# A change to a kernel

A Trainium2 kernel in raw Bass for eight cores. Each change is traced through the code before it is run; then its result is given, and at the end why.

## The inputs

From the reference program:

~~~python
kernel_name = 'mk_seq_postln_d1_jaxref_1024_95b335'
~~~

The reference program's inputs, by name, type and shape, before any split over the cores:

~~~text
L0_attn_x: float32 [2, 8192, 1024]
L0_attn_W_in: float32 [1024, 1024]
L0_attn_b_in: float32 [1024]
L0_attn_log_A: float32 [16, 64]
L0_attn_B_p: float32 [16, 64]
L0_attn_C_p: float32 [16, 64]
L0_attn_W_out: float32 [1024, 1024]
L0_attn_b_out: float32 [1024]
L0_attn_gamma: float32 [1024]
L0_attn_beta: float32 [1024]
L0_ffn_W_fc: float32 [4096, 1024]
L0_ffn_b_fc: float32 [4096]
L0_ffn_A_fc: float32 [16, 1024]
L0_ffn_B_fc: float32 [4096, 16]
L0_ffn_W_proj: float32 [1024, 4096]
L0_ffn_b_proj: float32 [1024]
L0_ffn_A_proj: float32 [16, 4096]
L0_ffn_B_proj: float32 [1024, 16]
~~~

## The kernel

This version passes the check below. Parts that the changes do not touch are left out, as marked.

~~~python
import contextlib
import numpy as np
import ml_dtypes
import concourse.bass as bass
import concourse.mybir as mybir
from concourse.bass_utils import run_bass_kernel_spmd
F32 = mybir.dt.float32
BF16 = mybir.dt.bfloat16
AF = mybir.ActivationFunctionType
ALU = mybir.AluOpType
AX = mybir.AxisListType.X
NCORES = 8
B, S, D = 2, 8192, 1024
TPC = B * S // NCORES
HALO = 512
NCH = D // 128
TT = 512
NT = TPC // TT
NB = TPC // 128
FF = 4096
NFCH = FF // 128
EPS = 1e-5
MAGIC = float(np.float32(1.5 * 2.0 ** 23))
C_BIN, C_LOGA, C_BP, C_CP = 0, 8, 16, 24
FCORD = [2, 6, 3, 7, 0, 4, 1, 5]
GPOS = {q: p for p, q in enumerate(FCORD)}
def gslot(m):
# ... lines 28 to 33 stand in the diff
    dt = lambda n, shp, dty, kind: nc.dram_tensor(n, shp, dty, kind=kind).ap()
    xTt = dt("xTt", [NT + 1, 128, 4096], F32, "ExternalInput")
    xtok = dt("xtok", [NB, 128, D], F32, "ExternalInput")
    winE = dt("winE", [128, 8, D], F32, "ExternalInput")
    woutT = dt("woutT", [128, 8, D], F32, "ExternalInput")
    wfcQ = dt("wfcQ", [8, 128, 4096], F32, "ExternalInput")
    wpjP = dt("wpjP", [8, 128, 4096], F32, "ExternalInput")
    afc4 = dt("afc4", [128, D], F32, "ExternalInput")
    bfc4 = dt("bfc4", [128, 2 * D], F32, "ExternalInput")
    apj4 = dt("apj4", [128, D], F32, "ExternalInput")
    bpj4 = dt("bpj4", [128, 2 * D], F32, "ExternalInput")
    cvec = dt("cvec", [128, 65], F32, "ExternalInput")
    bout = dt("bout", [1, D], F32, "ExternalInput")
    gam = dt("gam", [1, D], F32, "ExternalInput")
    bet = dt("bet", [1, D], F32, "ExternalInput")
    bpj = dt("bpj", [1, D], F32, "ExternalInput")
    identf = dt("identf", [128, 128], F32, "ExternalInput")
    identb = dt("identb", [128, 128], BF16, "ExternalInput")
    onesb = dt("onesb", [128, 128], BF16, "ExternalInput")
    yout = dt("yout", [TPC, D], F32, "ExternalOutput")
    aspill = dt("aspill", [NB, 128, D], F32, "Internal")
    es = contextlib.ExitStack()
    with es:
        sb = lambda n, shp, dty: es.enter_context(nc.sbuf_tensor(n, shp, dty))
        sm = lambda n: es.enter_context(nc.semaphore(n))
        addr = lambda h: nc.lookup_mloc(h).addr
        gat = lambda n, shp, dty, h, off=0: nc.alloc_sbuf_tensor_at(n, shp, dty, offset=addr(h) + off)
        wfc = [sb(f"wfc{i}", [128, 2, 8, 512], BF16) for i in range(4)]
        wpj = [sb(f"wpj{i}", [128, 2, 4, D], BF16) for i in range(4)]
        ybuf = [sb(f"ybuf{i}", [128, NCH, TT], BF16) for i in range(NT)]
        G = sb("G", [128, NFCH, TT], BF16)
        lnr = [sb(f"lnr{i}", [128, D], F32) for i in range(4)]
        srb = sb("srb", [128, 2, TT], F32)
        la = sb("la", [128, 2 * D], BF16)
# ... lines 68 to 74 left out
        smx = sb("smx", [128, 2], F32)
        sscal = sb("sscal", [128, 4], F32)
        carry = sb("carry", [128, 8], F32)
        nhalf = sb("nhalf", [128, 1], F32)
        mag = sb("mag", [128, 1], F32)
        veps = sb("veps", [128, 1], F32)
        st6 = sb("st6", [128, 2, 6], F32)
        mv1 = sb("mv1", [128, NB, 2], F32)
        sum2 = sb("sum2", [128, NB], F32)
        nmu2 = sb("nmu2", [128, NB], F32)
        ssq2 = sb("ssq2", [128, NB], F32)
        mv3 = sb("mv3", [128, NB, 2], F32)
        rs1 = sb("rs1", [128, NB], F32)
        rs2 = sb("rs2", [128, NB], F32)
        nb2 = sb("nb2", [128, NB], F32)
        rs3 = sb("rs3", [128, NB], F32)
        rawq = [gat(f"rawq{q}", [128, 4096], F32, wfc[q]) for q in range(4)]
# ... lines 92 to 99 stand in the diff
              gat("xr2", [128, NCH, TT], BF16, G)]
        gbc = gat("gbc", [128, D], F32, wpj[3])
        bbc = gat("bbc", [128, D], F32, wpj[3], 4096)
        bsp = gat("bsp", [128, D], BF16, wpj[3], 8192)
        idf = gat("idf", [128, 128], F32, wpj[3], 10240)
        onb = gat("onb", [128, 128], BF16, wpj[3], 10752)
# ... lines 106 to 112 stand in the diff
        fb = lambda n: pF[:, 512 * (n % 3):512 * (n % 3) + 512]
        pT = pF[:, 1536:2048].bitcast(BF16)
        pM = [pF[:, 1024:1152], pO[0][:, 0:128]]
        pH = lambda i: pF[:, 1024 * (i % 2):1024 * (i % 2) + 1024]
        opair = lambda *key: pO[O_IDX[key] % 2]
        d_const = sm("d_const")
        d_bout = sm("d_bout")
        d_idb = sm("d_idb")
        d_gb = sm("d_gb")
        d_x = [sm("d_x0"), sm("d_x1"), sm("d_x2")]
        d_win = [sm(f"d_win{i}") for i in range(4)]
        d_wout = sm("d_wout")
        d_lb = sm("d_lb")
# ... lines 126 to 138 stand in the diff
        c_nh = sm("c_nh")
        c_la = sm("c_la")
        f_full = sm("f_full")
        f_free = sm("f_free")
        o_full = sm("o_full")
        o_free = sm("o_free")
        k_full = sm("k_full")
        k_free = sm("k_free")
        h_full = sm("h_full")
        h_free = sm("h_free")
        t_full = sm("t_full")
        t_free = sm("t_free")
        s_scan = sm("s_scan")
        s_carry = sm("s_carry")
        s_yc = sm("s_yc")
        s_amax = sm("s_amax")
        s_mx = sm("s_mx")
        s_mxt = sm("s_mxt")
        s_scal = sm("s_scal")
# ... lines 158 to 164 left out
        l_pw2 = sm("l_pw2")
        l_rs1 = sm("l_rs1")
        l_t = sm("l_t")
        l_mu2 = sm("l_mu2")
        l_sq2 = sm("l_sq2")
        l_rs2 = sm("l_rs2")
        l_zb = sm("l_zb")
        e_a = sm("e_a")
        e_st = sm("e_st")
        e_mv = sm("e_mv")
        e_ve = sm("e_ve")
        e_z = sm("e_z")
        e_rs = sm("e_rs")
        e_out = sm("e_out")
        col = lambda base, c: sv[:, base + c:base + c + 1]
        WG = 8 * (NT + 1)
        fcg = lambda t, p: WG + 32 * t + p
        XSLOT = [1, 0, 2, 1, 0]
        C_BFC, C_HM = 32, 64
        qdst = lambda q: wfc[q % 4][:, q // 4, :, :]
        OCT = {0: (0, 0), 1: (1, 0), 2: (2, 0), 3: (0, 1), 4: (1, 1), 5: (2, 1), 6: (3, 0), 7: (3, 1)}
        pdst = lambda i: wpj[OCT[i // 4][0]][:, OCT[i // 4][1], i % 4, :]
        def praw(i):
# ... lines 188 to 196 stand in the diff
                fold_no[(q, k)] = len(fold_no)
        with nc.Block() as block:
            @block.sync
            def _(q):
                q.dma_start(out=sv[:], in_=cvec).then_inc(d_const, 16)
                q.wait_ge(c_nh, 1)
                for p in (0, 32, 64):
                    q.dma_start(out=lnr[0][p:p + 1, :], in_=bout).then_inc(d_bout, 16)
                q.dma_start(out=idb[:], in_=identb).then_inc(d_idb, 16)
                q.dma_start(out=onb[:], in_=onesb).then_inc(d_idb, 16)
                q.dma_start(out=idf[:], in_=identf).then_inc(d_idb, 16)
                def load_q(n):
                    q.dma_start(out=rawq[n][:], in_=wfcQ[n]).then_inc(d_q[n], 16)
                def load_x(b):
                    if b >= 4:
                        q.wait_ge(d_sp[b % 4], 16 * (b // 4))
                        q.wait_ge(l_zb, b - 3)
                    q.dma_start(out=lnr[b % 4][:], in_=xtok[b]).then_inc(d_xb[b % 4], 16)
                def spill(b):
                    q.wait_ge(o_free, O_IDX[("W", b)] + 1)
                    q.dma_start(out=aspill[b], in_=lnr[b % 4][:]).then_inc(d_sp[b % 4], 16)
                def load_p(n):
                    o, s = PORD[n]
                    if n == 0:
                        q.wait_ge(k_free, fold_no[(6, 7)] + 1)
                    elif n == 1:
                        q.wait_ge(k_free, fold_no[(7, 7)] + 1)
                    elif n == 7:
                        q.wait_ge(o_full, O_IDX[("W", 15)] + 1)
                    else:
# ... lines 227 to 247 stand in the diff
                q.wait_ge(s_carry, WG)
                q.wait_ge(s_yc, 32)
                q.dma_start(out=araw[:], in_=afc4).then_inc(d_la, 16)
                spill(0)
                spill(1)
# ... lines 253 to 306 stand in the diff
                    x = xr[XSLOT[n + 1]]
                    g.dma_start(out=x[:].rearrange("p c n -> p (c n)"), in_=xTt[n + 1]).then_inc(d_x[XSLOT[n + 1]], 16)
                load_tile(-1)
                for i in range(4):
                    g.dma_start(out=win[:, 2 * i:2 * i + 2, :, :].rearrange("p e c n -> p e (c n)"),
                                in_=winE[:, 2 * i:2 * i + 2, :]).then_inc(d_win[i], 16)
                g.memset(nhalf[:], -0.5)
                g.memset(lnr[0][:], 0.0).then_inc(c_nh, 1)
                load_tile(0)
                load_tile(1)
                g.wait_ge(d_bout, 48)
                g.memset(bsp[96:128, :], 0.0)
                g.drain()
                g.tensor_copy(bt[:], lnr[0][:])
                g.drain()
                g.tensor_copy(bsp[0:32, :], lnr[0][0:32, :])
                g.drain()
                g.tensor_tensor(lnr[0][:], lnr[0][:], bt[:], ALU.subtract)
                g.drain()
                g.tensor_copy(bsp[32:64, :], lnr[0][32:64, :])
                g.drain()
                g.tensor_copy(bt[64:96, :], lnr[0][64:96, :])
                g.drain()
                g.tensor_tensor(bsp[64:96, :], lnr[0][64:96, :], bt[64:96, :], ALU.subtract).then_inc(c_bsp, 1)
# ... lines 331 to 353 stand in the diff
                    g.wait_ge(l_pw2, b + 1)
                    g.tensor_tensor(nb2[:, b:b + 1], nmu2[:, b:b + 1], rs2[:, b:b + 1], ALU.mult).then_inc(l_rs2, 1)
                def rstd3(b):
                    g.wait_ge(e_mv, b + 1)
                    if b:
                        g.wait_ge(e_rs, b)
                    else:
                        g.wait_ge(l_pw2, NB)
                    g.tensor_scalar(veps[:], mv3[:, b, 1:2], EPS, None, ALU.add).then_inc(e_ve, 1)
                    g.wait_ge(e_ve, b + 1)
                    g.tensor_tensor(rs3[:, b:b + 1], veps[:], nhalf[:], ALU.pow).then_inc(e_rs, 1)
# ... lines 365 to 376 stand in the diff
                        g.wait_ge(k_full, 64)
# ... lines 378 to 385 stand in the diff
                    g.tensor_tensor(a[:], a[:], bpb[:], ALU.add).then_inc(e_a, 1)
                    if b >= 1:
                        rstd3(b - 1)
                rstd3(NB - 1)
            @block.tensor
            def _(t):
                def w_in(n):
                    xs = xr[XSLOT[n + 1]]
                    t.wait_ge(d_x[XSLOT[n + 1]], 16 if n < 2 else 32)
                    for e in range(NCH):
                        k0 = 8 * (n + 1) + e
                        if n < 0 and e % 2 == 0:
                            t.wait_ge(d_win[e // 2], 16)
                        if k0 >= 3:
                            t.wait_ge(f_free, k0 - 2)
                        for k in range(NCH):
                            mm = t.matmul(fb(k0), win[:, e, k, :], xs[:, k, :],
                                          start=(k == 0), stop=(k == NCH - 1))
                        mm.then_inc(f_full, 1)
                def o_wait(*key):
                    n = O_IDX[key]
# ... lines 407 to 430 stand in the diff
                        t.wait_ge(t_free, b)
                    for c in range(NCH):
                        mm = t.transpose(pT[:, 128 * c:128 * c + 128], zbf[:, b % 2, 128 * c:128 * c + 128], idb[:])
                    mm.then_inc(t_full, 1)
                def maxima(w):
                    t.wait_ge(s_mx, w + 1)
                    if w == 0:
                        t.wait_ge(f_free, WG)
# ... lines 439 to 447 stand in the diff
                        t.matmul(fb(n), la[:, c:c + 128], lb[:, 512 * (q % 4):512 * (q % 4) + 512],
                                 start=True, stop=True).then_inc(k_full, 1)
                def fold_pj(i):
                    if i == 0:
                        t.wait_ge(f_free, fcg(1, 0))
                    if i == 1:
                        t.wait_ge(t_free, NB)
                    if i >= 2:
                        t.wait_ge(h_free, i - 1)
                    for h in range(2):
                        c = D * (i // 16) + 512 * h
                        mm = t.matmul(pH(i)[:, 512 * h:512 * h + 512], la[:, 128 * (i % 16):128 * (i % 16) + 128],
                                      lb[:, c:c + 512], start=True, stop=True)
                    mm.then_inc(h_full, 1)
                def fc(tt, pos):
                    q = FCORD[pos]
                    if tt == 0:
                        t.wait_ge(k_free, 64)
                    if pos == 0:
                        t.wait_ge(t_free, 4 * tt + 4)
                    for mm_ in range(4):
                        n = fcg(tt, 4 * pos + mm_)
                        if tt == 1 and pos == 0 and mm_ < 3:
                            t.wait_ge(h_free, 32)
                        else:
                            t.wait_ge(f_free, n - 2)
                        for k in range(NCH):
                            mm = t.matmul(fb(n), qdst(q)[:, k, 128 * mm_:128 * mm_ + 128], ybuf[tt][:, k, :],
                                          start=(k == 0), stop=(k == NCH - 1))
                        mm.then_inc(f_full, 1)
                def proj_mm(b, h, m, first, last):
                    return t.matmul(opair("R", b)[:, 512 * h:512 * h + 512],
                                    G[:, gslot(m), 128 * (b % 4):128 * (b % 4) + 128],
                                    pdst(m)[:, 512 * h:512 * h + 512], start=first, stop=last)
                def proj(b):
                    o_wait("R", b)
                    for n in range(NFCH):
                        m = 4 * FCORD[n // 4] + n % 4
                        if b % 4 == 0:
                            t.wait_ge(f_free, fcg(b // 4, n + 1))
                        for h in range(2):
                            mm = proj_mm(b, h, m, n == 0, n == NFCH - 1)
                    mm.then_inc(o_full, 1)
                for n in range(-1, NT):
                    w_in(n)
                w_out(0)
                w_out(1)
# ... lines 495 to 522 stand in the diff
                fold_pj(1)
                o_wait("R", 0)
                o_wait("R", 1)
                for m in range(NFCH):
                    t.wait_ge(h_free, m + 1)
                    for b in range(2):
                        for h in range(2):
                            mm = proj_mm(b, h, m, m == 0, m == NFCH - 1)
                        if m == NFCH - 1:
                            mm.then_inc(o_full, 1)
                    if m + 2 < NFCH:
                        fold_pj(m + 2)
                proj(2)
                proj(3)
                for tt in range(1, NT):
                    for p in range(8):
                        fc(tt, p)
# ... lines 540 to 542 left out
            def _(s):
# ... lines 544 to 550 left out
                def evac_u(n):
                    e = n % 8
                    s.wait_ge(f_full, n + 1)
                    if n >= 4:
                        s.wait_ge(s_scan, n - 3)
                    s.activation(ub[:, n % 4, :], fb(n), AF.Identity, bias=cbb[:, e:e + 1],
                                 scale=cb[:, e:e + 1]).then_inc(f_free, 1)
                def y_cast(n):
                    s.wait_ge(s_scan, n + 1)
                    s.activation(ybuf[n // 8 - 1][:, n % 8, :], srb[:, n % 2, :], AF.Identity).then_inc(s_yc, 1)
                def z_square(b):
                    s.wait_ge(l_mu2, b + 1)
                    if b >= 2:
                        s.wait_ge(t_full, b - 1)
                    s.activation(zbf[:, b % 2, :], lnr[b % 4][:], AF.Square, bias=nmu2[:, b:b + 1],
                                 accum_out=ssq2[:, b:b + 1]).then_inc(l_sq2, 1)
                def z_cast(b):
                    s.wait_ge(l_rs2, b + 1)
                    if b >= 2:
                        s.wait_ge(t_full, b - 1)
                    s.activation(zbf[:, b % 2, :], lnr[b % 4][:], AF.Identity, scale=rs2[:, b:b + 1],
                                 bias=nb2[:, b:b + 1]).then_inc(l_zb, 1)
                def z_t(b):
                    s.wait_ge(t_full, b + 1)
                    s.activation(ybuf[b // 4][:, :, 128 * (b % 4):128 * (b % 4) + 128],
                                 pT.rearrange("p (c n) -> p c n", c=NCH), AF.Identity).then_inc(t_free, 1)
                def pass1_fc(q):
                    for j in range(4):
                        v = rawq[q][:, 1024 * j:1024 * j + 1024]
                        s.activation(v, v, AF.Identity, scale=sscal[:, 0:1], bias=mag[:]).then_inc(s_p1, 1)
                def pass1_pj(i):
# ... lines 582 to 591 stand in the diff
                    q = FCORD[p // 4]
                    m = 4 * q + p % 4
                    s.wait_ge(f_full, n + 1)
                    if tt and p == 0:
                        s.wait_ge(o_full, O_IDX[("R", 4 * tt - 1)] + 1)
                    s.activation(G[:, p, :], fb(n), AF.Gelu, bias=col(C_BFC, m),
                                 scale=sscal[:, 1:2]).then_inc(f_free, 1)
                for n in range(WG):
                    evac_u(n)
                    if n - 2 >= 8:
                        y_cast(n - 2)
                y_cast(WG - 2)
                y_cast(WG - 1)
# ... lines 605 to 645 stand in the diff
                        gelu(tt, p)
            @block.vector
            def _(v):
                v.memset(mag[:], MAGIC)
                v.wait_ge(d_const, 16)
                v.tensor_tensor(cb[:], sv[:, C_CP:C_CP + 8], sv[:, C_BP:C_BP + 8], ALU.mult).then_inc(c_cb, 1)
                v.wait_ge(c_cb, 1)
                v.tensor_tensor(cbb[:], cb[:], sv[:, C_BIN:C_BIN + 8], ALU.mult).then_inc(c_cb, 1)
                v.wait_ge(c_dec, 1)
                def scan(n):
                    e = n % 8
                    v.wait_ge(f_free, n + 1)
                    if n >= 10:
                        v.wait_ge(s_yc, n - 9)
                    if n >= 2:
                        v.wait_ge(s_carry, n - 1)
                    v.tensor_tensor_scan(srb[:, n % 2, :], decay[:, e:e + 1].broadcast_to([128, TT]),
                                         ub[:, n % 4, :], carry[:, e:e + 1] if n >= 8 else 0.0,
                                         ALU.mult, ALU.add).then_inc(s_scan, 1)
                def keep(n):
                    e = n % 8
                    v.wait_ge(s_scan, n + 1)
                    if n < 8:
                        v.tensor_tensor(carry[:, e:e + 1], srb[:, n % 2, TT - 1:TT], col(C_HM, 0),
                                        ALU.mult).then_inc(s_carry, 1)
                    else:
                        v.tensor_copy(carry[:, e:e + 1], srb[:, n % 2, TT - 1:TT]).then_inc(s_carry, 1)
                def amax_q(q, h):
                    if h == 0:
                        v.wait_ge(d_q[q], 16)
                    v.tensor_reduce(samax[:, 2 * q + h:2 * q + h + 1], rawq[q][:, 2048 * h:2048 * h + 2048], AX,
                                    ALU.max, apply_absolute_value=True).then_inc(s_amax, 1)
                def amax_p(n, h):
# ... lines 679 to 681 left out
                    v.tensor_reduce(samax[:, 16 + 2 * o + h:17 + 2 * o + h],
                                    rawp[s][:, 2 * h:2 * h + 2, :], mybir.AxisListType.XY,
# ... lines 684 to 687 left out
                def scales(w):
# ... lines 689 to 695 left out
                    v.tensor_single_scalar(sscal[:, 2 * w:2 * w + 1], sscal[:, 2 * w:2 * w + 1], 127.0,
                                           ALU.mult).then_inc(s_scal, 1)
                    v.wait_ge(s_scal, w + 1)
# ... lines 699 to 702 left out
                    if w == 0:
                        v.wait_ge(c_la, 1)
                        for g in range(2):
                            v.tensor_scalar(la[32 * g:32 * g + 32, D * g:D * g + D], araw[32 * g:32 * g + 32, :],
                                            r[32 * g:32 * g + 32, :], 2.0, ALU.mult, op1=ALU.mult
                                            ).then_inc(s_la, 1)
                    else:
                        for g in range(2):
                            v.tensor_scalar(la[0:64, D * g:D * g + D], araw[64 * g:64 * g + 64, :],
                                            r[64 * g:64 * g + 64, :], 2.0, ALU.mult, op1=ALU.mult
                                            ).then_inc(s_la, 1)
                def fold_fc(n):
                    q, k = FCORD[n // 8], n % 8
                    v.wait_ge(s_p1, n // 2 + 1)
                    v.wait_ge(k_full, n + 1)
                    if k:
                        v.wait_ge(k_free, fold_no[(q, k // 2)] + 1)
                    v.scalar_tensor_tensor(qdst(q)[:, k, :], rawq[q][:, 512 * k:512 * k + 512], MAGIC, fb(n),
                                           ALU.subtract, ALU.add).then_inc(k_free, 1)
                def fold_pj(i):
                    v.wait_ge(s_p1, 32 + i + 1)
                    v.wait_ge(h_full, i + 1)
                    if i:
                        v.wait_ge(h_free, i)
                    v.scalar_tensor_tensor(pdst(i), praw(i), MAGIC, pH(i), ALU.subtract,
                                           ALU.add).then_inc(h_free, 1)
# ... lines 729 to 735 left out
                def ln_stat1(b):
                    v.wait_ge(o_full, O_IDX[("W", b)] + 1)
                    stats(opair("W", b), st6, mv1, b, l_st1, l_mv1, b)
                def ln_gamma(b):
                    po = opair("W", b)
# ... lines 741 to 743 left out
                    v.scalar_tensor_tensor(po[:], po[:], mv1[:, b, 0:1], gbc[:], ALU.subtract,
                                           ALU.mult).then_inc(l_t, 1)
                def ln_add(b):
                    a = lnr[b % 4]
                    v.wait_ge(l_t, b + 1)
                    v.wait_ge(l_rs1, b + 1)
                    v.wait_ge(l_xb, b + 1)
                    v.scalar_tensor_tensor(a[:], opair("W", b)[:], rs1[:, b:b + 1], a[:], ALU.mult,
                                           ALU.add, accum_out=sum2[:, b:b + 1]).then_inc(o_free, 1)
                def ln_stat2(b):
                    v.wait_ge(o_free, O_IDX[("W", b)] + 1)
                    v.tensor_single_scalar(nmu2[:, b:b + 1], sum2[:, b:b + 1], -1.0 / D, ALU.mult).then_inc(l_mu2, 1)
                def ln(b):
                    ln_stat1(b)
                    ln_gamma(b)
                    ln_add(b)
# ... lines 760 to 766 stand in the diff
                                           ALU.add).then_inc(o_free, 1)
                    v.wait_ge(o_free, n + 1)
                    if b == 0:
                        v.wait_ge(l_mv1, NB)
                    stats(a, st6, mv3, b, e_st, e_mv, b)
                    v.wait_ge(e_rs, b + 1)
                    v.tensor_scalar(a[:], a[:], mv3[:, b, 0:1], rs3[:, b:b + 1], ALU.subtract,
                                    op1=ALU.mult).then_inc(e_out, 1)
                for n in range(WG):
# ... lines 776 to 797 stand in the diff
                    ln_gamma(b)
                    for k in range(4, 8):
                        fold_fc(n + k)
                    ln_add(b)
                    for k in range(8, 12):
                        fold_fc(n + k)
                    ln_stat2(b)
# ... lines 805 to 811 stand in the diff
                    ln_add(b)
                    ln_stat2(b)
                    ln_stat1(b + 1)
                    amax_p(p, 1)
# ... lines 816 to 821 stand in the diff
                amax_all(1)
                scales(1)
                for i in range(NFCH):
                    fold_pj(i)
                for b in range(NB):
                    final(b)
    return nc
def make_inputs_for_core(core, arrs):
    (x, w_in, b_in, log_a, b_p, c_p, w_out, b_out, gamma, beta,
     w_fc, b_fc, a_fc, b_fcm, w_proj, b_proj, a_proj, b_projm) = arrs
    b = core // 4
    t0 = (core % 4) * TPC
    if t0 == 0:
        xh = np.zeros((HALO, D), np.float32)
        hm = np.zeros((128, 1), np.float32)
    else:
# ... lines 838 to 840 left out
    xall = np.concatenate([xh, xs], axis=0).reshape(NT + 1, TT, NCH, 128)
    c = np.ascontiguousarray
    def packcols(*vecs):
        return c(np.concatenate([v.reshape(NCH, 128).T for v in vecs], axis=1))
# ... lines 845 to 848 left out
    return {
        "xTt": c(xall.transpose(0, 3, 2, 1).reshape(NT + 1, 128, 4096)),
        "xtok": c(xs.reshape(NB, 128, D)),
        "winE": c(w_in.reshape(8, 128, NCH, 128).transpose(3, 0, 2, 1).reshape(128, 8, D)),
        "woutT": c(w_out.T.reshape(8, 128, D).transpose(1, 0, 2)),
        "wfcQ": c(w_fc.reshape(8, 512, NCH, 128).transpose(0, 3, 2, 1).reshape(8, 128, 4096)),
# ... lines 855 to 863 left out
        "bet": c(beta.reshape(1, D)), "bpj": c(b_proj.reshape(1, D)),
# ... lines 865 to 868 left out
def kernel(L0_attn_x, L0_attn_W_in, L0_attn_b_in, L0_attn_log_A, L0_attn_B_p,
# ... lines 870 to 881 left out
    for c in range(NCORES):
        bidx = c // 4
        t0 = (c % 4) * TPC
        out[bidx, t0:t0 + TPC, :] = np.asarray(res.results[c]["yout"])
    return out
~~~

## The check

Each version is built for the chip and then run in the instruction-level simulator with its race detector on. The run must end, and the outputs must be finite and agree with the reference within bounds. A version can fail by a data race, a semaphore race, a deadlock, NaN or inf, wrong values, a read of memory that it has not written, or a refusal by the build. The simulator fills memory that was never written with NaN and refuses most reads of bytes that still belong to an earlier tile.

## Change 1, to the kernel above

~~~diff
--- before.py
+++ after.py
@@ -28,6 +28,8 @@
     return 4 * GPOS[m // 4] + m % 4
 O_IDX = {("W", b): b for b in range(NB)}
 O_IDX.update({("R", b): NB + b for b in range(NB)})
+PLACES = [0, 1, 2, 3, 4, 5, 6, 7, 0, 1, 2, 3, 4, 5, 6, 7, 2, 3, 4, 5]
+AGAIN = {12 + n: (s, PLACES[:n].count(s)) for n, s in enumerate(PLACES)}
 PORD = [(7, 0), (6, 2), (5, 0), (4, 2), (3, 0), (2, 2), (0, 0), (1, 1)]
 def build_nc():
     nc = bass.Bass("TRN2", target_bir_lowering=False, dynamic_dma_scratch_size=2048)
@@ -92,8 +94,8 @@
         rawq += [gat("rawq4", [128, 4096], F32, G), gat("rawq5", [128, 4096], F32, G, 16384)]
         rawq += [gat("rawq6", [128, 4096], F32, wpj[0]), gat("rawq7", [128, 4096], F32, wpj[2])]
         rawp = [gat(f"rawp{s}", [128, 4, D], F32, wpj[s]) for s in range(4)]
-        rre = [gat("rre0", [128, D], F32, ybuf[0]), gat("rre1", [128, D], F32, ybuf[0], 4096),
-               gat("rre2", [128, D], F32, srb)]
+        rre = [gat(f"rre{i}", [128, D], F32, wpj[3], 4096 * i) for i in range(4)]
+        rre += [gat("rre4", [128, D], F32, ybuf[0]), gat("rre5", [128, D], F32, srb), lnr[2], lnr[3]]
         win = gat("win", [128, 8, NCH, 128], BF16, wpj[0])
         wout = gat("wout", [128, NCH, D], BF16, wpj[1])
         xr = [gat("xr0", [128, NCH, TT], BF16, wpj[2]), gat("xr1", [128, NCH, TT], BF16, wpj[2], 8192),
@@ -106,7 +108,7 @@
         ub = gat("ub", [128, 4, TT], BF16, la)
         zbf = gat("zbf", [128, 2, D], BF16, wpj[3], 12288)
         araw = gat("araw", [128, D], F32, srb)
-        bpb = lnr[3]
+        bpb = gat("bpb", [128, D], F32, ybuf[0], 4096)
         bt = gat("bt", [128, D], BF16, lnr[1])
         pF = es.enter_context(nc.psum_tensor("pF", [128, 2048], F32))
         pO = [es.enter_context(nc.psum_tensor(f"pO{i}", [128, D], F32)) for i in range(2)]
@@ -126,13 +128,12 @@
         d_la = sm("d_la")
         d_q = [sm(f"d_q{i}") for i in range(8)]
         d_p = [sm(f"d_p{i}") for i in range(8)]
-        d_rs = [sm(f"d_rs{i}") for i in range(4)]
-        d_re = [sm(f"d_re{i}") for i in range(3)]
+        d_re = [sm(f"d_re{i}") for i in range(8)]
         d_xb = [sm(f"d_xb{i}") for i in range(4)]
         d_sp = [sm(f"d_sp{i}") for i in range(4)]
         d_bp = sm("d_bp")
-        d_a = [sm(f"d_a{i}") for i in range(3)]
-        d_out = [sm(f"d_out{i}") for i in range(3)]
+        d_a = [sm(f"d_a{i}") for i in range(4)]
+        d_out = [sm(f"d_out{i}") for i in range(4)]
         c_bsp = sm("c_bsp")
         c_dec = sm("c_dec")
         c_cb = sm("c_cb")
@@ -188,9 +189,8 @@
             o = i // 4
             if o < 3:
                 return rawp[o][:, i % 4, :]
-            if o < 6:
-                return rawp[3][:, i % 4, :]
-            return rre[(i - 24) % 3][:]
+            return rre[AGAIN[i][0]][:]
+        HALVES = [11, 14, 17, 20, 22, 25, 27, 30, 34, 37]
         fold_no = {}
         for q in FCORD:
             for k in range(NCH):
@@ -227,21 +227,27 @@
                         q.wait_ge(s_amax, 16 + 2 * (n - 1))
                     q.dma_start(out=rawp[s][:].rearrange("p c n -> p (c n)"), in_=wpjP[o]).then_inc(d_p[o], 16)
                 def load_again(i):
+                    place, nth = AGAIN[i]
+                    if nth:
+                        before = max(c for c in AGAIN if c < i and AGAIN[c][0] == place)
+                        q.wait_ge(h_free, before + 1)
                     q.dma_start(out=praw(i), in_=wpjP[i // 4][:, (i % 4) * D:(i % 4 + 1) * D]
-                                ).then_inc(d_rs[i % 4] if i < 24 else d_re[(i - 24) % 3], 16)
+                                ).then_inc(d_re[place], 16)
+                def load_a(b):
+                    q.dma_start(out=lnr[b % 4][:], in_=aspill[b]).then_inc(d_a[b % 4], 16)
                 q.wait_ge(d_win[3], 16)
                 load_q(0)
                 load_q(1)
                 load_q(2)
+                load_q(3)
+                load_q(5)
+                q.wait_ge(f_full, 24)
+                load_q(4)
                 q.dma_start(out=gbc[:], in_=gam.broadcast_to([128, D])).then_inc(d_gb, 16)
                 q.dma_start(out=bbc[:], in_=bet.broadcast_to([128, D])).then_inc(d_gb, 16)
-                load_q(3)
                 q.wait_ge(c_bsp, 1)
                 for b in range(4):
                     load_x(b)
-                load_q(5)
-                q.wait_ge(f_full, 24)
-                load_q(4)
                 q.wait_ge(f_full, WG)
                 load_q(6)
                 load_q(7)
@@ -253,54 +259,62 @@
                 load_x(4)
                 spill(2)
                 load_x(5)
-                spill(3)
-                load_x(6)
                 q.wait_ge(s_la, 2)
                 q.dma_start(out=araw[:], in_=apj4).then_inc(d_la, 16)
                 for i in range(4):
-                    spill(4 + i)
+                    spill(3 + i)
                     if i < 2:
                         load_p(i)
-                    load_x(7 + i)
+                    load_x(6 + i)
                 for i in range(4):
+                    spill(7 + 2 * i)
+                    if i < 3:
+                        load_x(10 + 2 * i)
                     spill(8 + 2 * i)
                     if i < 3:
                         load_x(11 + 2 * i)
-                    spill(9 + 2 * i)
-                    if i < 2:
-                        load_x(12 + 2 * i)
                     load_p(2 + i)
                 load_p(6)
                 load_p(7)
-                q.wait_ge(t_full, NB)
-                q.wait_ge(l_sq2, NB)
-                for i in (12, 13, 15):
-                    load_again(i)
+                for b in range(2):
+                    q.wait_ge(d_sp[b], 16 * 4)
+                    q.wait_ge(l_zb, NB - 3 + b)
+                    load_a(b)
+                q.wait_ge(d_sp[2], 16 * 4)
+                q.wait_ge(l_zb, NB - 1)
+                load_again(18)
+                spill(15)
                 q.wait_ge(d_sp[3], 16 * 4)
                 q.wait_ge(l_zb, NB)
-                q.dma_start(out=bpb[:], in_=bpj.broadcast_to([128, D])).then_inc(d_bp, 16)
-                for b in range(3):
-                    q.wait_ge(d_sp[b], 16 * 4)
-                    q.dma_start(out=lnr[b][:], in_=aspill[b]).then_inc(d_a[b], 16)
+                load_again(19)
+                load_again(12)
+                load_again(13)
+                q.wait_ge(t_full, NB)
+                load_again(15)
                 q.wait_ge(s_la, 4)
                 load_again(14)
+                load_again(17)
                 q.wait_ge(f_full, fcg(1, 0))
-                for i in range(24, 27):
+                load_again(16)
+                q.dma_start(out=bpb[:], in_=bpj.broadcast_to([128, D])).then_inc(d_bp, 16)
+                for i in range(20, 28):
                     load_again(i)
-                for i in range(16, 24):
-                    q.wait_ge(h_free, i - 3)
-                    load_again(i)
-                for i in range(27, 32):
-                    q.wait_ge(h_free, i - 2)
-                    load_again(i)
+                q.wait_ge(h_free, 27)
+                load_a(2)
+                load_again(28)
+                load_again(29)
+                q.wait_ge(h_free, 28)
+                load_a(3)
+                load_again(30)
+                load_again(31)
                 for b in range(NB):
                     q.wait_ge(e_out, b + 1)
-                    q.dma_start(out=yout[128 * b:128 * b + 128, :], in_=lnr[b % 3][:]).then_inc(d_out[b % 3], 16)
-                    if b + 3 < NB:
-                        q.wait_ge(d_out[b % 3], 16 * (b // 3 + 1))
-                        q.dma_start(out=lnr[b % 3][:], in_=aspill[b + 3]).then_inc(d_a[b % 3], 16)
-                for s in range(3):
-                    q.wait_ge(d_out[s], 16 * len(range(s, NB, 3)))
+                    q.dma_start(out=yout[128 * b:128 * b + 128, :], in_=lnr[b % 4][:]).then_inc(d_out[b % 4], 16)
+                    if b >= 1 and b + 3 < NB:
+                        q.wait_ge(d_out[(b - 1) % 4], 16 * ((b - 1) // 4 + 1))
+                        load_a(b + 3)
+                for s in range(4):
+                    q.wait_ge(d_out[s], 16 * (NB // 4))
             @block.gpsimd
             def _(g):
                 def load_tile(n):
@@ -331,23 +345,23 @@
                 g.drain()
                 g.wait_ge(f_full, 8)
                 load_tile(2)
-                g.dma_start(out=wout[:], in_=woutT).then_inc(d_wout, 16)
                 g.wait_ge(f_full, 16)
                 load_tile(3)
+                g.dma_start(out=wout[:], in_=woutT).then_inc(d_wout, 16)
                 g.dma_start(out=lb[:], in_=bfc4).then_inc(d_lb, 16)
                 def add_beta(b):
                     g.wait_ge(d_xb[b % 4], 16 * (b // 4 + 1))
                     g.tensor_tensor(lnr[b % 4][:], lnr[b % 4][:], bbc[:], ALU.add).then_inc(l_xb, 1)
                 def rstd1(b):
                     g.wait_ge(l_mv1, b + 1)
-                    if b:
-                        g.wait_ge(l_pw2, b)
+                    if b >= 2:
+                        g.wait_ge(l_pw2, b - 1)
                     g.tensor_scalar(veps[:], mv1[:, b, 1:2], EPS, None, ALU.add).then_inc(l_ve1, 1)
                     g.wait_ge(l_ve1, b + 1)
                     g.tensor_tensor(rs1[:, b:b + 1], veps[:], nhalf[:], ALU.pow).then_inc(l_rs1, 1)
                 def rstd2(b):
                     g.wait_ge(l_sq2, b + 1)
-                    g.wait_ge(l_rs1, b + 1)
+                    g.wait_ge(l_rs1, min(b + 2, NB))
                     g.tensor_scalar(veps[:], ssq2[:, b:b + 1], 1.0 / D, EPS, ALU.mult, op1=ALU.add).then_inc(l_ve2, 1)
                     g.wait_ge(l_ve2, b + 1)
                     g.tensor_tensor(rs2[:, b:b + 1], veps[:], nhalf[:], ALU.pow).then_inc(l_pw2, 1)
@@ -365,12 +379,13 @@
                 g.wait_ge(d_gb, 32)
                 for b in range(4):
                     add_beta(b)
+                g.wait_ge(s_scan, WG)
+                g.memset(la[:], 0.0).then_inc(c_la, 1)
+                rstd1(0)
                 for b in range(NB):
-                    rstd1(b)
+                    if b + 1 < NB:
+                        rstd1(b + 1)
                     rstd2(b)
-                    if b == 0:
-                        g.wait_ge(s_scan, WG)
-                        g.memset(la[:], 0.0).then_inc(c_la, 1)
                     if 1 <= b and b + 3 < NB:
                         add_beta(b + 3)
                     if b == 9:
@@ -378,8 +393,8 @@
                         g.dma_start(out=lb[:], in_=bpj4).then_inc(d_lb, 16)
                 g.wait_ge(d_bp, 16)
                 for b in range(NB):
-                    a = lnr[b % 3]
-                    g.wait_ge(d_a[b % 3], 16 * (b // 3 + 1))
+                    a = lnr[b % 4]
+                    g.wait_ge(d_a[b % 4], 16 * (b // 4 + 1))
                     g.tensor_scalar(a[:], a[:], rs2[:, b:b + 1], nb2[:, b:b + 1], ALU.mult,
                                     op1=ALU.add).then_inc(e_z, 1)
                     g.wait_ge(e_z, b + 1)
@@ -407,24 +422,26 @@
                     if n >= 2:
                         t.wait_ge(o_free, n - 1)
                     return pO[n % 2]
-                def w_out(b):
+                def w_half(b, h):
                     if b % 4 == 0:
                         t.wait_ge(s_yc, 8 * (b // 4) + 8)
                     if b == 0:
                         t.wait_ge(d_wout, 16)
                         t.wait_ge(c_bsp, 1)
                         t.wait_ge(d_idb, 48)
-                    po = o_wait("W", b)
-                    for h in range(2):
-                        t.matmul(po[:, 512 * h:512 * h + 512], onb[:], bsp[:, 512 * h:512 * h + 512],
-                                 start=True, stop=False)
+                    po = o_wait("W", b) if h == 0 else opair("W", b)
+                    t.matmul(po[:, 512 * h:512 * h + 512], onb[:], bsp[:, 512 * h:512 * h + 512],
+                             start=True, stop=False)
                     for e in range(NCH):
-                        for h in range(2):
-                            mm = t.matmul(po[:, 512 * h:512 * h + 512],
-                                          ybuf[b // 4][:, e, 128 * (b % 4):128 * (b % 4) + 128],
-                                          wout[:, e, 512 * h:512 * h + 512],
-                                          start=False, stop=(e == NCH - 1))
-                    mm.then_inc(o_full, 1)
+                        mm = t.matmul(po[:, 512 * h:512 * h + 512],
+                                      ybuf[b // 4][:, e, 128 * (b % 4):128 * (b % 4) + 128],
+                                      wout[:, e, 512 * h:512 * h + 512],
+                                      start=False, stop=(e == NCH - 1))
+                    if h:
+                        mm.then_inc(o_full, 1)
+                def w_out(b):
+                    w_half(b, 0)
+                    w_half(b, 1)
                 def trans(b):
                     t.wait_ge(l_zb, b + 1)
                     if b:
@@ -439,9 +456,9 @@
                     else:
                         t.wait_ge(o_free, O_IDX[("W", NB - 1)] + 1)
                     t.transpose(pM[w], smx[:, w:w + 1].broadcast_to([128, 128]), idf[:]).then_inc(s_mxt, 1)
-                def fold_fc(q):
-                    for k in range(NCH):
-                        n = fold_no[(q, k)]
+                def fold_fc(n0, n1):
+                    for n in range(n0, n1):
+                        q, k = FCORD[n // 8], n % 8
                         if n >= 3:
                             t.wait_ge(k_free, n - 2)
                         c = D * (q // 4) + 128 * k
@@ -495,28 +512,33 @@
                 w_out(2)
                 trans(0)
                 w_out(3)
+                maxima(0)
                 trans(1)
-                maxima(0)
                 w_out(4)
-                trans(2)
                 t.wait_ge(s_la, 2)
                 t.wait_ge(d_lb, 16)
                 for i in range(4):
-                    w_out(5 + i)
-                    fold_fc(FCORD[2 * i])
-                    fold_fc(FCORD[2 * i + 1])
-                    trans(3 + i)
-                for p in range(8):
+                    n = 16 * i
+                    fold_fc(n, n + 6)
+                    trans(2 + i)
+                    fold_fc(n + 6, n + 12)
+                    w_half(5 + i, 0)
+                    fold_fc(n + 12, n + 16)
+                    w_half(5 + i, 1)
+                for p in range(7):
                     fc(0, p)
+                    trans(6 + 2 * p if p == 0 else 5 + 2 * p)
+                    if p < 4:
+                        w_out(9 + 2 * p)
                     if 1 <= p < 5:
                         trans(6 + 2 * p)
-                    if p < 4:
-                        w_out(9 + 2 * p)
-                    if p < 5:
-                        trans(7 + 2 * p)
                     if p < 3:
                         w_out(10 + 2 * p)
+                    if p == 5:
+                        break
+                fc(0, 6)
                 maxima(1)
+                fc(0, 7)
                 t.wait_ge(s_la, 4)
                 t.wait_ge(d_lb, 32)
                 fold_pj(0)
@@ -582,10 +604,9 @@
                     o = i // 4
                     if o < 3:
                         s.wait_ge(d_p[o], 16)
-                    elif o < 6:
-                        s.wait_ge(d_rs[i % 4], 16 * (o - 2))
                     else:
-                        s.wait_ge(d_re[(i - 24) % 3], 16 * ((i - 24) // 3 + 1))
+                        place, nth = AGAIN[i]
+                        s.wait_ge(d_re[place], 16 * (nth + 1))
                     s.activation(praw(i), praw(i), AF.Identity, scale=sscal[:, 2:3], bias=mag[:]).then_inc(s_p1, 1)
                 def gelu(tt, p):
                     n = fcg(tt, p)
@@ -605,41 +626,46 @@
                 z_square(0)
                 z_cast(0)
                 z_square(1)
+                z_t(0)
                 z_cast(1)
-                z_t(0)
                 z_square(2)
+                z_t(1)
                 z_cast(2)
-                z_t(1)
-                z_square(3)
-                z_cast(3)
-                z_t(2)
                 s.wait_ge(s_scal, 1)
                 pass1_fc(FCORD[0])
                 pass1_fc(FCORD[1])
                 for i in range(4):
                     if i < 3:
                         pass1_fc(FCORD[2 * i + 2])
-                    z_square(4 + i)
+                    z_t(2 + i)
+                    z_square(3 + i)
                     if i < 3:
                         pass1_fc(FCORD[2 * i + 3])
-                    z_cast(4 + i)
-                    z_t(3 + i)
+                    z_cast(3 + i)
                 for p in range(8):
+                    first = 6 if p == 0 else 5 + 2 * p
                     for k in range(4):
                         gelu(0, 4 * p + k)
+                        if p == 7:
+                            pass1_pj(k)
                         if 1 <= p < 5 and k == 0:
+                            z_square(6 + 2 * p)
+                        if 1 <= p < 6 and k == 1:
+                            z_cast(first)
+                        if 1 <= p < 5 and k == 3:
+                            z_t(first)
                             z_cast(6 + 2 * p)
-                            z_square(7 + 2 * p)
-                        if 1 <= p < 5 and k == 2:
-                            z_cast(7 + 2 * p)
+                    if p == 0:
+                        z_t(6)
                     if 1 <= p < 5:
                         z_t(6 + 2 * p)
+                    if p == 5:
+                        z_t(15)
                     if p < 5:
-                        z_t(7 + 2 * p)
-                    if p < 4:
-                        z_square(8 + 2 * p)
-                s.wait_ge(s_scal, 2)
-                for i in range(NFCH):
+                        z_square(7 + 2 * p)
+                    if p == 6:
+                        s.wait_ge(s_scal, 2)
+                for i in range(4, NFCH):
                     pass1_pj(i)
                 for tt in range(1, NT):
                     for p in range(32):
@@ -760,7 +786,7 @@
                     ln_stat2(b)
                 def final(b):
                     n = O_IDX[("R", b)]
-                    a = lnr[b % 3]
+                    a = lnr[b % 4]
                     v.wait_ge(o_full, n + 1)
                     v.wait_ge(e_a, b + 1)
                     v.scalar_tensor_tensor(a[:], pO[n % 2][:], sscal[:, 3:4], a[:], ALU.mult,
@@ -776,22 +802,23 @@
                     scan(n)
                     if n:
                         keep(n - 1)
-                    if n >= 8 and n % 8 in (2, 4, 6):
-                        i = 3 * (n // 8 - 1) + (n % 8) // 2 - 1
-                        amax_q([0, 1, 2, 3, 5, 4][i // 2], i % 2)
+                    if n in HALVES:
+                        i = HALVES.index(n)
+                        amax_q([0, 1, 2, 3, 5][i // 2], i % 2)
                 keep(WG - 1)
                 ln(0)
+                amax_q(4, 0)
+                amax_q(4, 1)
                 ln(1)
                 amax_q(6, 0)
                 amax_q(6, 1)
-                ln(2)
                 amax_q(7, 0)
                 amax_q(7, 1)
                 amax_all(0)
-                ln(3)
+                ln(2)
                 scales(0)
                 for i in range(4):
-                    b, n = 4 + i, 16 * i
+                    b, n = 3 + i, 16 * i
                     ln_stat1(b)
                     for k in range(4):
                         fold_fc(n + k)
@@ -805,7 +832,7 @@
                     for k in range(12, 16):
                         fold_fc(n + k)
                 for p in range(4):
-                    b = 8 + 2 * p
+                    b = 7 + 2 * p
                     ln_stat1(b)
                     amax_p(p, 0)
                     ln_gamma(b)
@@ -816,6 +843,7 @@
                     ln_gamma(b + 1)
                     ln_add(b + 1)
                     ln_stat2(b + 1)
+                ln(15)
                 for n in range(4, 8):
                     amax_p(n, 0)
                     amax_p(n, 1)
~~~

### Trace

1. The hunks, in order.
 - `PLACES`/`AGAIN`: place and use count for chunks 12..31.
 - `rre`: eight places, namely four quarters of `wpj[3]`, `ybuf[0]`, `srb`, `lnr[2]` and `lnr[3]`.
 - `bpb` moves to `ybuf[0]`+4096.
 - Semaphores: `d_rs` goes, `d_re` becomes 8, `d_a` and `d_out` become 4.
 - `praw` and `HALVES`.
 - Sync queue: load order, spills, reloads, output ring of four.
 - GpSimd: `wout` later, `la` memset earlier, `rstd1` one block ahead.
 - PE: `w_half`, `fold_fc(n0, n1)`, new order of `trans`, `maxima`, `fc`.
 - ScalarE: `pass1_pj` waits and z order.
 - Vector: `lnr[b % 4]`, amax places, ln shifted by one block, `ln(15)`.

2. Bytes of the places. `wpj[3]` holds 2·4·1024·2 = 16384 B, so `rre0..3` fit exactly. `rre4` is `ybuf[0]` 0..4095, and `bpb` is 4096..8191 of its 8192. `srb` is 4096 B. No new SBUF is allocated, and three extra semaphores are small against the 256 on the core, of which some are reserved.

3. Are old contents dead when the first use of each place lands?
 - Chunks 12 and 13 cover `gbc` and `bbc`. The queue has passed `q.wait_ge(l_zb, NB)`, which follows `ln_gamma(15)` and `add_beta(15)`.
 - Chunk 15 covers `zbf`, after `t_full` 16.
 - Chunk 14 covers `bsp`, `idf`, `onb`, after `s_la` 4, which follows `maxima(1)`.
 - Chunk 17 covers `araw` in `srb`, also after `s_la` 4.
 - Chunk 16 and `bpb` cover `ybuf[0]`, after `f_full` fcg(1,0) = 72, when every tt = 0 matmul is complete.
 - Chunk 18 goes to `lnr[2]` after `d_sp[2]` 64 (spills 2, 6, 10, 14) and `l_zb` 15 (block 14).
 - Chunk 19 goes to `lnr[3]` after spill 15 and `l_zb` 16.

 All are closed by named waits.

4. Reuse. Chunk 20 has place 0, nth 1, before = 12, so it waits `h_free` 13; fold 12 has then read the place. Chunk 27 waits 20. Chunks 28..31 use places 2, 3, 4, 5, with before = 22, 23, 24, 25. ScalarE waits 16·(nth+1): 32 for chunk 20, 48 for chunk 28. Each earlier load was consumed before the next increment, so the count is unambiguous.

5. Do fold outputs run over live raw chunks? Octets 6 and 7 go to `wpj[3]`. Fold 24 writes bytes 0..2047, over chunk 20, already folded. Fold 28 writes 8192..10239 from its own source at 8192..12287: write 2j never passes read 4j, and `if i: v.wait_ge(h_free, i)` orders neighbours. Fold 29 writes 10240..12287, the tail of chunk 28, already read. Fold 30 writes over chunk 29, already folded. Chunks 30 and 31 are read from `ybuf[0]` and `srb`. Nothing live is hit.

6. `load_a(2)` follows `h_free` 27, after fold 26, the last use of `lnr[2]`; `load_a(3)` follows 28. Chunks 26 and 27 were issued before those waits, so no cycle exists. In the output loop, b = 1 waits `d_out[0]` 16 and loads block 4; b = 12 waits `d_out[3]` 48 and loads block 15. `final(b)` needs `rstd3(b)`, which GpSimd reaches after block b+1's load, issued after `e_out` b-1. That advances. The tail waits 64 on each of four.

7. The shared `veps` on GpSimd is the delicate part, since `rstd1` and `rstd2` both write it. Order is rstd1(0), rstd1(1), rstd2(0), rstd1(2), rstd2(1)...
 - rstd1(b), b ≥ 2, waits `l_pw2` b-1, which is rstd2(b-2).
 - rstd2(b) waits `l_rs1` b+2, which is rstd1(b+1).
 - Is rstd1(1) open after rstd1(0)? It waits `l_mv1` 2; Vector runs `ln_stat1(1)` after `ln_add(0)`, which waited `l_rs1` 1. Ordered.
 - Is rstd2(15) open after rstd2(14)? `l_rs1` 16 does not cover it. But it waits `l_sq2` 16; ScalarE issues z_square(15) after z_cast(14), which waited `l_rs2` 15, whose producer waited `l_pw2` 15. Ordered too.

8. Deadlock, start of the ln chain. z_cast(0) now needs stat1(1), from w_out(1), which precedes trans(0). `maxima(0)` needs `s_mx`, hence amax of 4, 6, 7: load 4 after `f_full` 24, loads 6 and 7 after `f_full` WG. It also follows w_out(3), needing `o_free` 2 from `ln(1)`. trans(1) needs stat1(2), which follows `amax_all(0)`; w_out(2) is already done. The moved `la` memset waits only `s_scan` WG, so `c_la` is met.

9. Fold loop, i = 0. ScalarE's z_cast(2) precedes pass1 and needs stat1(3), which Vector issues before its first fold. PE does folds 0..5 (`k_free` up to 3), trans(2), folds 6..11, then w_half(5,0) with `o_free` 4 from ln_add(3), placed before Vector's fold 8. z_cast(3) needs stat1(4), after folds 12..15, whose `s_p1` 8 exists. i = 3: z_cast(6) needs stat1(7) after fold 63; w_out(7) was at i = 2, and add_beta(8) has spill 4 and `l_zb` 5. It moves.

10. `fc` phase. p = 0: trans(6), w_out(9), w_out(10). p = 1: z_square(8), z_cast(7), z_t(7), z_cast(8), matching PE's trans(7), w_out(11), trans(8), w_out(12). load_x(11) needs `l_zb` 8, from z_cast(7). p = 4: trans 13 and 14; p = 5: trans 15, then `break`. Spills run 0..14 before the reload part and load_x reaches 15. load_x(15) needs `l_zb` 12 and spill 11 landed; both come before `ln(15)`. `maxima(1)` after fc(0,6) needs amax of octets, not gelu of p = 7, and ScalarE's `s_scal` 2 wait comes after the p = 6 gelus. No cycle.

11. PSUM. `w_half` starts each 512-column half in its own 2 KiB bank, so a start in one half clears nothing of the other; the Trainium skill gives the zero region as the bank. `pM[1]` in `pO[0]` waits `o_free` 16. fold_pj(1) uses pT's bank after `t_free` 16, and the `fb` banks after `f_free` 72.

12. Early loads. `HALVES` has ten entries below 40, covering q 0, 1, 2, 3, 5; 4, 6, 7 follow, so `s_amax` reaches 16. `rawq5` at G+16384 misses `xr2` at 0..8191; `rawq4` waits `f_full` 24, the end of w_in(1), which reads xr2. `wout` keeps its `d_wout` wait.

13. Unseen lines hold `stats`, parts of `scales` and `amax_all`; nothing printed needs more from them than before. The riskiest new access is rstd2(15)'s write of `veps` after rstd2(14), closed transitively by `g.wait_ge(l_sq2, b + 1)` through z_cast(14). No fault was met; the forecast is a pass.

Verdict before the run: it passes the check (chance of passing: 86 in 100).

### Result

The version passed the check. It also gave the right result on a Trainium2 chip.

## Why change 1 passed

A near version deadlocked:

~~~text
DeadlockException: Deadlock detected!
simulate(): machine quiescent with 5 timeline(s) still parked — deadlock:
  Core 0: DVE waits for PE, PE waits for DVE.
  Core 0: DVE is stuck at I-5124 (EventSemaphore, just before kernel.py:747): k_full (Sem164) is 4 and must be >= 5. PE I-1219 (Matmult, kernel.py:465) would add 1, but comes 11 instructions after I-1208, where PE is stuck; 59 more instructions would add to it.
  Core 0: PE is stuck at I-1208 (EventSemaphore, just before kernel.py:433): o_free (Sem163) is 3 and must be >= 4. DVE I-5142 (TensorScalarPtr, kernel.py:778) would add 1, but comes 18 instructions after I-5124, where DVE is stuck; 28 more instructions would add to it.
[cut]
~~~

From that version to this one:

~~~diff
--- before.py
+++ after.py
@@ -520,11 +520,10 @@
                 for i in range(4):
                     n = 16 * i
-                    fold_fc(n, n + 4)
+                    fold_fc(n, n + 6)
+                    trans(2 + i)
+                    fold_fc(n + 6, n + 12)
                     w_half(5 + i, 0)
-                    fold_fc(n + 4, n + 8)
+                    fold_fc(n + 12, n + 16)
                     w_half(5 + i, 1)
-                    fold_fc(n + 8, n + 12)
-                    trans(2 + i)
-                    fold_fc(n + 12, n + 16)
                 for p in range(7):
                     fc(0, p)
~~~

The near version broke at the PE order in `for i in range(4):`. At i = 0, Vector issues `ln_stat1(3)`, folds 0 to 3, `ln_gamma(3)`, folds 4 to 7, then `ln_add(3)`, which raises `o_free` to 4. On PE, `w_half(5, 0)` calls `o_wait`, whose `t.wait_ge(o_free, n - 1)` asks for 4. So PE must issue the matmuls of folds 4 to 7 before that call.

The near version issued only `fold_fc(n, n + 4)` first. Its message shows both ends: Vector at fold 4 has `k_full` 4 and needs 5, while PE has `o_free` 3 and needs 4. The `k_full` increment sits behind the parked PE wait, and the `o_free` increment behind the parked Vector wait.

Here `fold_fc(n, n + 6)` and `fold_fc(n + 6, n + 12)` precede `w_half(5 + i, 0)`. Fold 7 needs `k_free` 5, which Vector supplies before `ln_add(3)`; fold 11 needs 9, supplied by fold 8 just after it. `trans(2 + i)` between them is safe: at i = 0, `z_cast(2)` depends through `rstd1(3)` on `ln_stat1(3)`, which Vector issues before its folds. The rule, in-order queues with waits on each other, comes from the code and the message.

The trace in hindsight. The forecast was right. Step 9 decided it: it placed PE's folds 0 to 11 before `w_half(5,0)`, matched `o_free` 4 to `ln_add(3)`, and put that before Vector's fold 8, which is the cycle that parked the near version. Step 13 named the `veps` pair as riskiest; its ordering through `z_cast(14)` recounts correctly, though the near run failed at the PE order instead. Step 13 set aside the left-out lines of `stats`, `scales` and `amax_all`; the passing run settles that doubt for the simulator, and the right result on the chip for that run there.

To carry over. When matmul groups for two pipelines are interleaved on one in-order engine, check at each accumulator wait that every matmul its consumer needs before freeing that accumulator has already been issued.
